# A change to a kernel

A Trainium2 kernel in Tile for eight cores. Each change is traced through the code before it is run; then its result is given, and at the end why.

## The inputs

From the reference program:

~~~python
kernel_name = 'mk_macaron_d1_jaxref_r8_884b83'
~~~

The reference program's inputs, by name, type and shape, before any split over the cores:

~~~text
L0_attn_hidden_states: bfloat16 [8, 512, 128]
L0_attn_Wq: bfloat16 [128, 128]
L0_attn_bq: bfloat16 [128]
L0_attn_Wk: bfloat16 [128, 128]
L0_attn_bk: bfloat16 [128]
L0_attn_Wv: bfloat16 [128, 128]
L0_attn_bv: bfloat16 [128]
L0_attn_Wo: bfloat16 [128, 128]
L0_attn_bo: bfloat16 [128]
L0_attn_memory_keys: bfloat16 [1, 4096, 128]
L0_attn_memory_values: bfloat16 [1, 4096, 128]
L0_attn_memory_age: bfloat16 [1, 4096]
L0_ffn_gate_w: bfloat16 [8, 128]
L0_ffn_expert_bias: bfloat16 [8]
L0_ffn_w_up: bfloat16 [8, 176, 128]
L0_ffn_w_down: bfloat16 [8, 128, 176]
L0_ffn_shared_w_up: bfloat16 [176, 128]
L0_ffn_shared_w_down: bfloat16 [128, 176]
~~~

## The kernel

This version passes the check below. Lines that stand in the diff are not repeated here, as marked.

~~~python
import concourse.tile as tile
from concourse import bass, mybir
from concourse.masks import make_identity
F32 = mybir.dt.float32
BF = mybir.dt.bfloat16
ACTF = mybir.ActivationFunctionType
ALU = mybir.AluOpType
AX = mybir.AxisListType
P = 128
NT = 4
D = 128
NU = 14
MC = 32
SCALE = 128.0 ** -0.5
def input_shard_spec():
    return {"L0_attn_hidden_states": (("core_a", "core_b", "hbm"), None, None)}
# ... lines 17 to 22 stand in the diff
        tc.sbuf_pool(name="work", bufs=2) as wk,
        tc.psum_pool(name="ps", bufs=1) as ps,
    ):
        xt = cst.tile([P, NT, D], BF, name="xt")
        nc.sync.dma_start(out=xt[:], in_=x_in[0].rearrange("(p t) d -> p t d", p=P))
        wuA = cst.tile([P, 8, D], BF, name="wuA")
# ... lines 29 to 345 stand in the diff
                cc.remote_dma_broadcast_einops(ev[i][:].rearrange("p r t d -> p r (t d)"), o3[i][:].rearrange("p t d -> p (t d)"),
                                               remote_sem=cc.sems[i], repeat="R p f -> S p R f")
            for i in range(len(groups)):
                cc.wait_inc(cc.sems[i], 16, acquire=[ev[i][:]])
        of = out.rearrange("r (p t) d -> p r t d", p=P)
        for i, (t0, n) in enumerate(groups):
            nc.sync.dma_start(out=of[:, :, t0:t0 + n, :], in_=ev[i][:])
~~~

## The check

Each version is built for the chip and then run in the instruction-level simulator with its race detector on. The run must end, and the outputs must be finite and agree with the reference within bounds. A version can fail by a data race, a semaphore race, a deadlock, NaN or inf, wrong values, a read of memory that it has not written, or a refusal by the build. The simulator fills memory that was never written with NaN and refuses most reads of bytes that still belong to an earlier tile. Tile gives a tile its slot at its first write; tiles of one tag take their slots in the order in which the code first writes them, while other ready work may be reordered; a deadlock over slots is found when the kernel is built.

## Change 1, to the kernel above

~~~diff
--- before.py
+++ after.py
@@ -17,6 +17,7 @@
 def kernel(tc, ins, outs):
     nc = tc.nc
     out = outs[0]
+    groups = [(0, 2), (2, 2)]
     x_in = ins["L0_attn_hidden_states"]
     with (
         tc.sbuf_pool(name="const", bufs=1) as cst,
@@ -29,317 +30,468 @@
         nc.scalar.dma_start(out=wuA[:], in_=ins["L0_ffn_w_up"][:, 0:128, :].rearrange("e h d -> h e d"))
         gw = cst.tile([8, D], BF, name="gw")
         nc.sync.dma_start(out=gw[:], in_=ins["L0_ffn_gate_w"][:, :])
-        eb = cst.tile([P, 8], BF, name="eb")
-        nc.sync.dma_start(out=eb[:], in_=ins["L0_ffn_expert_bias"][:].unsqueeze(0).to_broadcast([P, 8]))
+        wsu = cst.tile([88, 2, D], BF, name="wsu")
+        nc.sync.dma_start(out=wsu[:], in_=ins["L0_ffn_shared_w_up"].rearrange("(p c) d -> p c d", c=2))
         wuB = cst.tile([P, 4, D], BF, name="wuB")
         nc.gpsimd.memset(wuB[:], 0.0)
         wu2 = ins["L0_ffn_w_up"][:, 128:176, :].rearrange("(k a) h d -> a h k d", a=2)
         for a in range(2):
             nc.scalar.dma_start(out=wuB[64 * a:64 * a + 48, :, :], in_=wu2[a])
-        wsu = cst.tile([88, 2, D], BF, name="wsu")
-        nc.sync.dma_start(out=wsu[:], in_=ins["L0_ffn_shared_w_up"].rearrange("(p c) d -> p c d", c=2))
         wd = cst.tile([P, 8, 176], BF, name="wd")
-        nc.scalar.dma_start(out=wd[:], in_=ins["L0_ffn_w_down"].rearrange("e d h -> d e h"))
+        nc.sync.dma_start(out=wd[:], in_=ins["L0_ffn_w_down"].rearrange("e d h -> d e h"))
         wsd = cst.tile([P, 176], BF, name="wsd")
-        nc.sync.dma_start(out=wsd[:], in_=ins["L0_ffn_shared_w_down"][:, :])
-        wq = cst.tile([P, D], BF, name="wq")
-        nc.sync.dma_start(out=wq[:], in_=ins["L0_attn_Wq"][:, :])
-        bq = cst.tile([P, 1], BF, name="bq")
-        nc.sync.dma_start(out=bq[:], in_=ins["L0_attn_bq"][:].unsqueeze(1))
+        nc.scalar.dma_start(out=wsd[:], in_=ins["L0_ffn_shared_w_down"][:, :])
+        eb = cst.tile([P, 8], BF, name="eb")
+        nc.scalar.dma_start(out=eb[:], in_=ins["L0_ffn_expert_bias"][:].unsqueeze(0).to_broadcast([P, 8]))
         kk = cst.tile([P, MC, D], BF, name="kk")
         nc.sync.dma_start(out=kk[:], in_=ins["L0_attn_memory_keys"][0].rearrange("(p c) d -> p c d", c=MC))
+        wq = cst.tile([P, D], BF, name="wq")
+        bq = cst.tile([P, 1], BF, name="bq")
         wo = cst.tile([P, D], BF, name="wo")
-        nc.sync.dma_start(out=wo[:], in_=ins["L0_attn_Wo"][:, :])
         bo = cst.tile([P, D], BF, name="bo")
-        nc.sync.dma_start(out=bo[:], in_=ins["L0_attn_bo"][:].unsqueeze(0).to_broadcast([P, D]))
         vv = cst.tile([P, MC, 130], BF, name="vv")
-        nc.gpsimd.memset(vv[:, :, 128:130], 1.0)
         nc.sync.dma_start(out=vv[:, :, 0:128], in_=ins["L0_attn_memory_values"][0].rearrange("(p c) d -> p c d", c=MC))
         ident = cst.tile([P, P], BF, name="ident")
         make_identity(nc, ident[:])
+        nc.gpsimd.dma_start(out=wq[:], in_=ins["L0_attn_Wq"][:, :])
+        nc.gpsimd.dma_start(out=wo[:], in_=ins["L0_attn_Wo"][:, :])
+        nc.gpsimd.dma_start(out=bq[:], in_=ins["L0_attn_bq"][:].unsqueeze(1))
+        nc.gpsimd.dma_start(out=bo[:], in_=ins["L0_attn_bo"][:].unsqueeze(0).to_broadcast([P, D]))
+        junk = cst.tile([P, 512], BF, name="junk")
         mhalf = cst.tile([P, NT], F32, name="mhalf")
-        nc.vector.memset(mhalf[:], -0.5)
         avgm = cst.tile([P, P], BF, name="avgm")
-        nc.vector.memset(avgm[:], -SCALE / P)
         cen = cst.tile([P, P], BF, name="cen")
-        nc.gpsimd.tensor_scalar(out=cen[:], in0=ident[:], scalar1=-1.0 / P, scalar2=None, op0=ALU.add)
         ones = cst.tile([P, P], BF, name="ones")
-        nc.vector.memset(ones[:], 1.0)
         selk = cst.tile([64, 9], BF, name="selk")
-        nc.vector.tensor_tensor(out=selk[:], in0=ident[0:64, 0:9], in1=ident[0:64, 9:18], op=ALU.add)
-        nc.vector.tensor_tensor(out=selk[:], in0=selk[:], in1=ident[0:64, 32:41], op=ALU.add)
-        nc.vector.tensor_tensor(out=selk[:], in0=selk[:], in1=ident[0:64, 41:50], op=ALU.add)
         sel = cst.tile([64, 9, P], BF, name="sel")
-        nc.gpsimd.tensor_copy(sel[:], selk[:].unsqueeze(2).to_broadcast([64, 9, P]))
-        rgx = {}
-        for nm in ("f0", "f1", "g0", "g1"):
-            rgx[nm] = cst.tile([P, 2, 2, 32], BF, name="rgx" + nm)
-            nc.gpsimd.memset(rgx[nm][:], 0.0)
-        def mm(o, l, r, start=True, stop=True):
-            nc.tensor.matmul(out=o, lhsT=l, rhs=r, start=start, stop=stop, skip_group_check=True)
-        def tpose(o, i, n=P):
-            nc.tensor.transpose(o, i, ident[0:n, 0:n])
-        def big(name, shape, dt):
-            return ps.tile(shape, dt, name=name, tag="sc", bufs=2)
-        def small(name, shape, dt):
-            return ps.tile(shape, dt, name=name, tag="up", bufs=2)
         gT = cst.tile([P, 8], BF, name="gT")
         S8 = cst.tile([P, 8], F32, name="S8")
         wuT = cst.tile([P, NU, P], BF, name="wuT")
         wdT = cst.tile([P, NU, D], BF, name="wdT")
         wdB = cst.tile([P, 4, 2, 64], BF, name="wdB")
-        nc.gpsimd.memset(wdB[:], 0.0)
         wqT = cst.tile([P, D], BF, name="wqT")
         woT = cst.tile([P, D], BF, name="woT")
         kT = cst.tile([P, MC, P], BF, name="kT")
-        def prep_gate():
-            t0 = small("ptg", [P, 512], BF)
-            tpose(t0[:, 0:8], gw[:], 8)
-            nc.vector.tensor_copy(gT[:], t0[:, 0:8])
-            t1 = small("pts", [P, 8], F32)
-            mm(t1[:], ones[:], gT[:])
-            nc.vector.tensor_copy(S8[:], t1[:])
-        def prep_up():
-            t1 = big("pt", [P, 16, P], BF)
-            for c in range(8):
-                tpose(t1[:, c, :], wuA[:, c, :])
-            for c in range(4):
-                tpose(t1[:, 8 + c, :], wuB[:, c, :])
-            for c in range(2):
-                tpose(t1[:, 12 + c, 0:88], wsu[:, c, :], 88)
-            nc.scalar.copy(wuT[:, 0:8, :], t1[:, 0:8, :])
-            nc.vector.tensor_copy(wuT[:, 12:14, 0:88], t1[:, 12:14, 0:88])
-            nc.vector.tensor_copy(wuT[:, 8:12, :], t1[:, 8:12, :])
-        def prep_down():
-            nc.vector.tensor_copy(wdB[:, :, :, 0:48], wd[:, :, 128:176].rearrange("d (k a) h -> d k a h", a=2))
-            t1 = big("pt", [P, 16, P], BF)
-            wsdf = wsd[:].rearrange("d (p c) -> d c p", c=2)
-            for c in range(8):
-                tpose(t1[:, c, :], wd[:, c, 0:128])
-            for c in range(4):
-                tpose(t1[:, 8 + c, :], wdB[:, c, :, :].rearrange("d a h -> d (a h)"))
-            for c in range(2):
-                tpose(t1[0:88, 12 + c, :], wsdf[:, c, :])
-            tpose(t1[:, 14, :], wq[:])
-            tpose(t1[:, 15, :], wo[:])
-            nc.scalar.copy(wdT[:, 0:8, :], t1[:, 0:8, :])
-            nc.vector.tensor_copy(wdT[:, 8:12, :], t1[:, 8:12, :])
-            nc.vector.tensor_copy(wdT[0:88, 12:14, :], t1[0:88, 12:14, :])
-            nc.vector.tensor_copy(wqT[:], t1[:, 14, :])
-            nc.vector.tensor_copy(woT[:], t1[:, 15, :])
-        def prep_k():
-            for h in range(2):
-                t1 = big("pt", [P, 16, P], BF)
-                for c in range(16):
-                    tpose(t1[:, c, :], kk[:, h * 16 + c, :])
-                nc.vector.tensor_copy(kT[:, h * 16:h * 16 + 8, :], t1[:, 0:8, :])
-                nc.scalar.copy(kT[:, h * 16 + 8:h * 16 + 16, :], t1[:, 8:16, :])
-        def stats(src, n, nm, rs):
+        shift = cst.tile([P, 1], F32, name="shift")
+        RX1 = cst.tile([P, NT, 2, 32], BF, name="RX1")
+        RX2 = {}
+        for i in range(len(groups)):
+            RX2[i] = cst.tile([P, groups[i][1], 2, 32], BF, name=f"RX2_{i}")
+        V, A, G = nc.vector, nc.scalar, nc.gpsimd
+        def mm(o, l, r, start=True, stop=True):
+            nc.tensor.matmul(out=o, lhsT=l, rhs=r, start=start, stop=stop, skip_group_check=True)
+        def tpose(o, i, n=P):
+            nc.tensor.transpose(o, i, ident[0:n, 0:n])
+        def psum(name, shape, dt, tag):
+            return ps.tile(shape, dt, name=name, tag=tag, bufs=2 if tag in ("sc", "up") else 1)
+        qT = {}
+        x1, x1b, x2, o3 = {}, {}, {}, {}
+        def ln_stats(src, n, nm):
             st = wk.tile([P, n, 6], F32, name="st" + nm, tag="st")
             mv = wk.tile([P, n, 2], F32, name="mv" + nm, tag="mv")
-            for t in range(n):
-                nc.vector.bn_stats(st[:, t, :], src[:, t, :])
-            for t in range(n):
-                nc.vector.bn_aggr(mv[:, t, :], st[:, t, :])
-            nc.gpsimd.tensor_scalar(out=rs, in0=mv[:, :, 1:2], scalar1=1e-5, scalar2=None, op0=ALU.add)
-            nc.gpsimd.tensor_tensor(out=rs, in0=rs, in1=mhalf[:, 0:n].unsqueeze(2), op=ALU.pow)
-            return mv
-        def layernorm_T(src, n, nm):
             rs = wk.tile([P, n, 1], F32, name="rs" + nm, tag="rs")
-            mv = stats(src, n, nm, rs[:])
+            for t in range(n):
+                V.bn_stats(st[:, t, :], src[:, t, :])
+            for t in range(n):
+                V.bn_aggr(mv[:, t, :], st[:, t, :])
+            V.tensor_scalar(out=rs[:], in0=mv[:, :, 1:2], scalar1=1e-5, scalar2=None, op0=ALU.add)
+            G.tensor_tensor(out=rs[:], in0=rs[:], in1=mhalf[:, 0:n].unsqueeze(2), op=ALU.pow)
+            return mv, rs
+        def ln_T(src, n, nm, tag):
+            mv, rs = ln_stats(src, n, nm)
+            yield
             xn = wk.tile([P, n, D], BF, name="xn" + nm, tag="xn")
             for t in range(n):
-                nc.vector.tensor_scalar(out=xn[:, t, :], in0=src[:, t, :], scalar1=mv[:, t, 0:1], scalar2=rs[:, t, :],
-                                        op0=ALU.subtract, op1=ALU.mult)
-            pt = small("xp" + nm, [P, n, P], BF)
+                V.tensor_scalar(out=xn[:, t, :], in0=src[:, t, :], scalar1=mv[:, t, 0:1], scalar2=rs[:, t, :],
+                                op0=ALU.subtract, op1=ALU.mult)
+            yield
+            pt = psum("xp" + nm, [P, n, P], BF, tag)
             for t in range(n):
                 tpose(pt[:, t, :], xn[:, t, :])
             xT = wk.tile([P, n * P], BF, name="xT" + nm, tag="xT")
-            nc.vector.tensor_copy(xT[:].rearrange("p (t k) -> p t k", t=n), pt[:])
-            return xT
-        def ffn(src, n, nm, exact, act_share):
+            V.tensor_copy(xT[:].rearrange("p (t k) -> p t k", t=n), pt[:])
+            yield xT
+        def pre(i):
+            n = groups[i][1]
             N = n * P
-            rg = wk.tile([P, n, 9], F32, name="rg" + nm, tag="rg")
-            RX = rgx[nm]
-            lg = None
-            if exact:
-                pt = small("xp" + nm, [P, n, P], BF)
-                for t in range(n):
-                    tpose(pt[:, t, :], src[:, t, :])
-                xT = wk.tile([P, N], BF, name="xT" + nm, tag="xT")
-                nc.vector.tensor_copy(xT[:].rearrange("p (t k) -> p t k", t=n), pt[:])
-                mv = stats(src, n, nm, rg[:, :, 8:9])
-                xcp = small("xc" + nm, [P, N], F32)
-                mm(xcp[:], cen[:], xT[:])
-                xc = wk.tile([P, N], F32, name="xcs" + nm, tag="xcs")
-                nc.scalar.copy(xc[:], xcp[:])
-            else:
-                xT = layernorm_T(src, n, nm)
-                xc = xT
-            lg = small("lg" + nm, [P, n, 8], F32)
+            nm = f"a{i}"
+            xT = None
+            for xT in ln_T(x1[i], n, nm, "dn"):
+                yield
+            qp = psum("qp" + nm, [P, N], F32, "dn")
+            mm(qp[:], wqT[:], xT[:])
+            qT[i] = wk.tile([P, N], BF, name="qT" + nm, tag="qT")
+            V.tensor_scalar(out=qT[i][:], in0=qp[:], scalar1=bq[:, 0:1], scalar2=None, op0=ALU.add)
+            yield
+        def make_shift(i):
+            sp = psum("smp", [P, 512], F32, "sc")
+            mm(sp[:], qT[i][:, 0:P], kT[:, 0:4, :].rearrange("p a b -> p (a b)"))
+            mx = wk.tile([P, 1], BF, name="mx", tag="mx")
+            V.reduce_max(mx[:], sp[:], axis=AX.X)
+            mp = psum("mp", [P, 1], F32, "dn")
+            mm(mp[:], avgm[:], mx[:])
+            V.tensor_copy(shift[:], mp[:])
+        def att(i):
+            n = groups[i][1]
+            N = n * P
+            nm = f"a{i}"
+            per = 1024 // N
+            S = MC // per
+            av = None
+            prs = {}
+            for s in range(S + 2):
+                if s < S:
+                    sc = psum("sc" + nm, [P, per, N], F32, "sc")
+                    for j in range(per):
+                        mm(sc[:, j, :], kT[:, s * per + j, :], qT[i][:])
+                    prs[s] = wk.tile([P, per, N], BF, name="pr" + nm, tag="pr", bufs=4)
+                    A.activation(out=prs[s][:], in_=sc[:], func=ACTF.Exp, bias=shift[:, 0:1], scale=SCALE)
+                if s >= 2:
+                    if av is None:
+                        av = psum("av" + nm, [P, n, 129], F32, "av")
+                    for j in range(per):
+                        c = (s - 2) * per + j
+                        for t in range(n):
+                            mm(av[:, t, :], prs[s - 2][:, j, t * P:(t + 1) * P], vv[:, c, 0:129], start=(c == 0 and t == 0), stop=(c == MC - 1))
+                yield
+            rc = wk.tile([P, n, 1], F32, name="rc" + nm, tag="rc")
+            V.reciprocal(rc[:], av[:, :, 128:129])
+            mo = wk.tile([P, n, D], BF, name="mo" + nm, tag="mo")
+            V.tensor_tensor(out=mo[:], in0=av[:, :, 0:128], in1=rc[:].to_broadcast([P, n, D]), op=ALU.mult)
+            yield
+            mp2 = psum("mT" + nm, [P, n, P], BF, "av")
+            for t in range(n):
+                tpose(mp2[:, t, :], mo[:, t, :])
+            moT = wk.tile([P, n, P], BF, name="moT" + nm, tag="moT")
+            V.tensor_copy(moT[:], mp2[:])
+            yield
+            op = psum("op" + nm, [P, n, D], F32, "av")
+            for t in range(n):
+                mm(op[:, t, :], moT[:, t, :], woT[:])
+            x2[i] = cst.tile([P, n, D], F32, name=f"x2_{i}")
+            V.tensor_tensor(out=x2[i][:], in0=op[:], in1=x1b[i][:], op=ALU.add)
+            yield
+        def gate2(i, act):
+            n = groups[i][1]
+            N = n * P
+            nm = f"g{i}"
+            xT = None
+            for xT in ln_T(x2[i], n, nm, "up"):
+                yield None
+            lg = psum("lg" + nm, [P, n, 8], F32, "up")
             for t in range(n):
                 mm(lg[:, t, :], xT[:, t * P:(t + 1) * P], gT[:])
             th = wk.tile([P, n, 8], F32, name="th" + nm, tag="th")
-            if exact:
-                nl = wk.tile([P, n, 8], F32, name="nl" + nm, tag="nl")
-                for t in range(n):
-                    nc.vector.scalar_tensor_tensor(out=nl[:, t, :], in0=S8[:], scalar=mv[:, t, 0:1], in1=lg[:, t, :],
-                                                   op0=ALU.mult, op1=ALU.subtract)
-                nc.vector.tensor_tensor(out=nl[:], in0=nl[:], in1=rg[:, :, 8:9].to_broadcast([P, n, 8]), op=ALU.mult)
-                nc.scalar.activation(out=th[:], in_=nl[:], func=ACTF.Tanh, scale=-0.5)
-            else:
-                nc.scalar.activation(out=th[:], in_=lg[:], func=ACTF.Tanh, scale=0.5)
+            A.activation(out=th[:], in_=lg[:], func=ACTF.Tanh, scale=0.5)
+            yield None
             sg = wk.tile([P, n, 8], F32, name="sg" + nm, tag="sg")
-            nc.vector.tensor_scalar(out=sg[:], in0=th[:], scalar1=0.5, scalar2=0.5, op0=ALU.mult, op1=ALU.add)
+            V.tensor_scalar(out=sg[:], in0=th[:], scalar1=0.5, scalar2=0.5, op0=ALU.mult, op1=ALU.add)
             bi = wk.tile([P, n, 8], F32, name="bi" + nm, tag="bi")
-            nc.vector.tensor_tensor(out=bi[:], in0=sg[:], in1=eb[:].unsqueeze(1).to_broadcast([P, n, 8]), op=ALU.add)
-            if exact:
-                nc.vector.tensor_tensor(out=sg[:], in0=sg[:], in1=rg[:, :, 8:9].to_broadcast([P, n, 8]), op=ALU.mult)
+            V.tensor_tensor(out=bi[:], in0=sg[:], in1=eb[:].unsqueeze(1).to_broadcast([P, n, 8]), op=ALU.add)
             m8 = wk.tile([P, n, 8], F32, name="m8" + nm, tag="m8")
             for t in range(n):
-                nc.vector.max(out=m8[:, t, :], in_=bi[:, t, :])
-            if exact:
-                for t in range(n):
-                    nc.vector.scalar_tensor_tensor(out=rg[:, t, 0:8], in0=bi[:, t, :], scalar=m8[:, t, 1:2], in1=sg[:, t, :],
-                                                   op0=ALU.is_ge, op1=ALU.mult)
-                rb = rg[:].unsqueeze(2).to_broadcast([P, n, 2, 9])
-                nc.vector.tensor_copy(RX[:, :, :, 0:9], rb)
-                nc.vector.tensor_tensor(out=RX[:, :, :, 9:18], in0=rb, in1=RX[:, :, :, 0:9], op=ALU.subtract)
-            else:
-                for t in range(n):
-                    nc.vector.scalar_tensor_tensor(out=RX[:, t, :, 0:8], in0=bi[:, t, :].unsqueeze(1).to_broadcast([P, 2, 8]),
-                                                   scalar=m8[:, t, 1:2], in1=sg[:, t, :].unsqueeze(1).to_broadcast([P, 2, 8]),
-                                                   op0=ALU.is_ge, op1=ALU.mult)
-            gp = small("gp" + nm, [64, N], BF)
-            for t in range(n):
-                tpose(gp[:, t * P:(t + 1) * P], RX[:, t, :, :].rearrange("p a b -> p (a b)"))
-            gT2 = wk.tile([64, N], BF, name="gT2" + nm, tag="gT2")
-            nc.vector.tensor_copy(gT2[:], gp[:])
-            def bcast(o, e):
-                i = 32 * (e % 2)
-                mm(o, sel[i:i + 32, e, :], gT2[i:i + 32, :])
-            if exact:
-                xs = wk.tile([P, N], BF, name="xs" + nm, tag="xs")
-                b = small("bs" + nm, [P, N], F32)
-                bcast(b[:], 8)
-                nc.vector.tensor_tensor(out=xs[:], in0=b[:], in1=xc[:], op=ALU.mult)
-            else:
-                xs = xT
+                V.max(out=m8[:, t, :], in_=bi[:, t, :])
+            for t in range(n):
+                V.scalar_tensor_tensor(out=RX2[i][:, t, :, 0:8], in0=bi[:, t, :].unsqueeze(1).to_broadcast([P, 2, 8]),
+                                       scalar=m8[:, t, 1:2], in1=sg[:, t, :].unsqueeze(1).to_broadcast([P, 2, 8]),
+                                       op0=ALU.is_ge, op1=ALU.mult)
+            yield None
+            gp = psum("gp" + nm, [64, N], BF, "up")
+            for t in range(n):
+                tpose(gp[:, t * P:(t + 1) * P], RX2[i][:, t, :, :].rearrange("p a b -> p (a b)"))
+            gr = wk.tile([64, N], BF, name="gr" + nm, tag="gr")
+            V.tensor_copy(gr[:], gp[:])
+            yield (xT[:], xT[:], gr[:])
+        def ffn(nm, n, xs, xc, gr, utag, act_relu, pool_sq, fin):
+            N = n * P
+            U = 512 // N
             xg = wk.tile([P, 8, N], BF, name="xg" + nm, tag="xg")
             h = wk.tile([P, NU, N], BF, name="h" + nm, tag="h")
+            dn = None
+            todo, sqs = [], []
             cnt = [0]
-            def evac(u, lo, rows):
-                r = wk.tile([P, 2, N], BF, name="r" + nm, tag="r", bufs=3)
+            nd = [0]
+            def bcast(o, e):
+                r0 = 32 * (e % 2)
+                mm(o, sel[r0:r0 + 32, e, :], gr[r0:r0 + 32, :])
+            def evac(u, lo, m, rows):
+                r = wk.tile([P, m, N], BF, name="r" + nm, tag="r", bufs=4)
                 k = cnt[0]
                 cnt[0] += 1
-                if act_share and k % 2 == 0:
-                    nc.scalar.activation(out=r[0:rows], in_=u[0:rows], func=ACTF.Relu)
+                on_act = k in act_relu
+                if on_act:
+                    A.activation(out=r[0:rows], in_=u[0:rows], func=ACTF.Relu)
                 else:
-                    nc.vector.tensor_scalar(out=r[0:rows], in0=u[0:rows], scalar1=0.0, scalar2=None, op0=ALU.max)
-                nc.vector.tensor_tensor(out=h[0:rows, lo:lo + 2, :], in0=r[0:rows], in1=r[0:rows], op=ALU.mult)
-            us = small("us" + nm, [P, 2, N], F32)
+                    V.tensor_scalar(out=r[0:rows], in0=u[0:rows], scalar1=0.0, scalar2=None, op0=ALU.max)
+                def sq():
+                    (G if k in pool_sq else V).tensor_tensor(out=h[0:rows, lo:lo + m, :], in0=r[0:rows], in1=r[0:rows], op=ALU.mult)
+                if on_act or k in pool_sq:
+                    sqs.append(sq)
+                else:
+                    sq()
+                todo.append((lo, m, rows))
+            def flush_sq():
+                while sqs:
+                    sqs.pop(0)()
+            def downs(keep):
+                nonlocal dn
+                while len(todo) > keep:
+                    lo, m, rows = todo.pop(0)
+                    if dn is None:
+                        dn = psum("dn" + nm, [P, n, D], F32, "dn")
+                    for c in range(lo, lo + m):
+                        for t in range(n):
+                            mm(dn[:, t, :], h[0:rows, c, t * P:(t + 1) * P], wdT[0:rows, c, :], start=(nd[0] == 0), stop=(nd[0] == NU * n - 1))
+                            nd[0] += 1
+            if xs is None:
+                xst = wk.tile([P, N], BF, name="xs" + nm, tag="xs")
+                b = psum("bs" + nm, [P, N], F32, "up")
+                bcast(b[:], 8)
+                V.tensor_tensor(out=xst[:], in0=b[:], in1=xc, op=ALU.mult)
+                xs = xst[:]
+            Q = 8 // (2 * U)
+            def scale(q):
+                E0 = 2 * U * q
+                xq = xg[:, E0:E0 + 2 * U, :].rearrange("p (j i) n -> p i j n", i=2)
+                bt = [psum(f"b{k}" + nm, [P, U, N], F32, "up") for k in range(2)]
+                for j in range(U):
+                    for k in range(2):
+                        bcast(bt[k][:, j, :], E0 + 2 * j + k)
+                for k in range(2):
+                    V.tensor_tensor(out=xq[:, k], in0=bt[k][:], in1=xc.unsqueeze(1).to_broadcast([P, U, N]), op=ALU.mult)
+            scale(0)
+            us = psum("us" + nm, [P, 2, N], F32, utag)
             for c in range(2):
-                mm(us[0:88, c, :], wuT[:, 12 + c, 0:88], xs[:])
-            evac(us, 12, 88)
-            for q in range(2):
-                bt = [small(f"b{q}{i}" + nm, [P, 2, N], F32) for i in range(2)]
-                for j in range(2):
-                    for i in range(2):
-                        bcast(bt[i][:, j, :], 4 * q + 2 * j + i)
-                xq = xg[:, 4 * q:4 * q + 4, :].rearrange("p (j i) n -> p i j n", i=2)
-                for i in range(2):
-                    nc.vector.tensor_tensor(out=xq[:, i], in0=bt[i][:], in1=xc[:].unsqueeze(1).to_broadcast([P, 2, N]), op=ALU.mult)
-                for c in range(4 * q, 4 * q + 4, 2):
-                    u = small("u" + nm, [P, 2, N], F32)
-                    for k in range(2):
+                mm(us[0:88, c, :], wuT[:, 12 + c, 0:88], xs)
+            evac(us, 12, 2, 88)
+            yield
+            for q in range(Q):
+                E0 = 2 * U * q
+                for c in range(E0, E0 + 2 * U, U):
+                    u = psum("u" + nm, [P, U, N], F32, utag)
+                    for k in range(U):
                         mm(u[:, k, :], wuT[:, c + k, :], xg[:, c + k, :])
-                    evac(u, c, P)
-                u = small("v" + nm, [P, 2, N], F32)
-                for k in range(2):
-                    m = 2 * q + k
+                    flush_sq()
+                    evac(u, c, U, P)
+                    downs(2)
+                    yield
+                if q + 1 < Q:
+                    scale(q + 1)
+                u = psum("v" + nm, [P, U, N], F32, utag)
+                for k in range(U):
+                    m = E0 // 2 + k
                     for a in range(2):
                         mm(u[64 * a:64 * a + 64, k, :], wuT[:, 8 + m, 64 * a:64 * a + 64], xg[:, 2 * m + a, :])
-                evac(u, 8 + 2 * q, P)
-            dn = ps.tile([P, n, D], F32, name="dn" + nm, tag="dn", bufs=1)
-            order = [12, 13, 0, 1, 2, 3, 8, 9, 4, 5, 6, 7, 10, 11]
-            for j, c in enumerate(order):
-                rows = 88 if c >= 12 else P
-                for t in range(n):
-                    mm(dn[:, t, :], h[0:rows, c, t * P:(t + 1) * P], wdT[0:rows, c, :], start=(j == 0 and t == 0), stop=(j == NU - 1))
-            return dn
-        shift = cst.tile([P, 1], F32, name="shift")
-        def attn(x1, n, nm, make_shift):
-            N = n * P
-            xT = layernorm_T(x1, n, nm)
-            qp = small("qp" + nm, [P, N], F32)
-            mm(qp[:], wqT[:], xT[:])
-            qT = wk.tile([P, N], BF, name="qT" + nm, tag="qT")
-            nc.vector.tensor_scalar(out=qT[:], in0=qp[:], scalar1=bq[:, 0:1], scalar2=None, op0=ALU.add)
-            if make_shift:
-                sp = big("smp", [P, 512], F32)
-                mm(sp[:], qT[:, 0:P], kT[:, 0:4, :].rearrange("p a b -> p (a b)"))
-                mx = wk.tile([P, 1], BF, name="mx", tag="mx")
-                nc.vector.reduce_max(mx[:], sp[:], axis=AX.X)
-                mp = small("mp", [P, 1], F32)
-                mm(mp[:], avgm[:], mx[:])
-                nc.vector.tensor_copy(shift[:], mp[:])
-            av = ps.tile([P, n, 129], F32, name="av" + nm, tag="av", bufs=1)
-            per = 1024 // N
-            for s in range(MC // per):
-                sc = big("sc" + nm, [P, per, N], F32)
-                for j in range(per):
-                    mm(sc[:, j, :], kT[:, s * per + j, :], qT[:])
-                pr = wk.tile([P, per, N], BF, name="pr" + nm, tag="pr", bufs=3)
-                nc.scalar.activation(out=pr[:], in_=sc[:], func=ACTF.Exp, bias=shift[:, 0:1], scale=SCALE)
-                for j in range(per):
-                    c = s * per + j
-                    for t in range(n):
-                        mm(av[:, t, :], pr[:, j, t * P:(t + 1) * P], vv[:, c, 0:129], start=(c == 0 and t == 0), stop=(c == MC - 1))
-            rc = wk.tile([P, n, 1], F32, name="rc" + nm, tag="rc")
-            nc.vector.reciprocal(rc[:], av[:, :, 128:129])
-            mo = wk.tile([P, n, D], BF, name="mo" + nm, tag="mo")
-            nc.vector.tensor_tensor(out=mo[:], in0=av[:, :, 0:128], in1=rc[:].to_broadcast([P, n, D]), op=ALU.mult)
-            mp2 = ps.tile([P, n, P], BF, name="mT" + nm, tag="av", bufs=1)
-            for t in range(n):
-                tpose(mp2[:, t, :], mo[:, t, :])
-            moT = wk.tile([P, n, P], BF, name="moT" + nm, tag="moT")
-            nc.vector.tensor_copy(moT[:], mp2[:])
-            op = ps.tile([P, n, D], F32, name="op" + nm, tag="av", bufs=1)
-            for t in range(n):
-                mm(op[:, t, :], moT[:, t, :], woT[:])
-            return op
-        groups = [(0, 2), (2, 2)]
-        x1 = {}
-        x1b = {}
-        x2 = {}
-        o3 = {}
-        def run_ffn1(i):
+                flush_sq()
+                evac(u, 8 + E0 // 2, U, P)
+                downs(2)
+                yield
+            flush_sq()
+            while todo:
+                downs(len(todo) - 1)
+                if todo:
+                    yield
+            fin(dn)
+            yield
+        def fin1(i):
             t0, n = groups[i]
-            dn = ffn(xt[:, t0:t0 + n, :], n, f"f{i}", True, i == 0)
-            x1[i] = cst.tile([P, n, D], F32, name=f"x1_{i}")
-            nc.vector.scalar_tensor_tensor(out=x1[i][:], in0=dn[:], scalar=0.5, in1=xt[:, t0:t0 + n, :], op0=ALU.mult, op1=ALU.add)
-            x1b[i] = cst.tile([P, n, D], F32, name=f"x1b_{i}")
-            nc.gpsimd.tensor_tensor(out=x1b[i][:], in0=x1[i][:], in1=bo[:].unsqueeze(1).to_broadcast([P, n, D]), op=ALU.add)
-        def run_attn(i):
-            t0, n = groups[i]
-            op = attn(x1[i], n, f"a{i}", i == 0)
-            x2[i] = cst.tile([P, n, D], F32, name=f"x2_{i}")
-            nc.vector.tensor_tensor(out=x2[i][:], in0=op[:], in1=x1b[i][:], op=ALU.add)
-        def run_ffn2(i):
-            t0, n = groups[i]
-            dn = ffn(x2[i], n, f"g{i}", False, i == 1)
-            o3[i] = cst.tile([P, n, D], BF, name=f"o3_{i}")
-            nc.vector.scalar_tensor_tensor(out=o3[i][:], in0=dn[:], scalar=0.5, in1=x2[i][:], op0=ALU.mult, op1=ALU.add)
-        prep_gate()
-        prep_up()
-        prep_down()
-        run_ffn1(0)
-        prep_k()
-        run_ffn1(1)
-        run_attn(0)
-        run_attn(1)
-        run_ffn2(0)
-        run_ffn2(1)
+            def f(dn):
+                x1[i] = cst.tile([P, n, D], F32, name=f"x1_{i}")
+                V.scalar_tensor_tensor(out=x1[i][:], in0=dn[:], scalar=0.5, in1=xt[:, t0:t0 + n, :], op0=ALU.mult, op1=ALU.add)
+                x1b[i] = cst.tile([P, n, D], F32, name=f"x1b_{i}")
+                G.tensor_tensor(out=x1b[i][:], in0=x1[i][:], in1=bo[:].unsqueeze(1).to_broadcast([P, n, D]), op=ALU.add)
+            return f
+        def fin2(i):
+            n = groups[i][1]
+            def f(dn):
+                o3[i] = cst.tile([P, n, D], BF, name=f"o3_{i}")
+                V.scalar_tensor_tensor(out=o3[i][:], in0=dn[:], scalar=0.5, in1=x2[i][:], op0=ALU.mult, op1=ALU.add)
+            return f
+        def run(*gens):
+            live = [list(g) if isinstance(g, tuple) else [g, 1] for g in gens]
+            while live:
+                for g in list(live):
+                    for _ in range(g[1]):
+                        try:
+                            next(g[0])
+                        except StopIteration:
+                            live.remove(g)
+                            break
+        def step(g, k=1):
+            for _ in range(k):
+                try:
+                    next(g)
+                except StopIteration:
+                    return
+        ET = mybir.EngineType
+        with tc.manual_schedule(engines={ET.PE, ET.Activation, ET.DVE, ET.Pool}):
+            V.memset(junk[:], 1.0)
+            V.memset(mhalf[:], -0.5)
+            V.memset(avgm[:], -SCALE / P)
+            V.memset(ones[:], 1.0)
+            V.memset(RX1[:], 0.0)
+            G.memset(wdB[:], 0.0)
+            for i in RX2:
+                G.memset(RX2[i][:], 0.0)
+            G.memset(vv[:, :, 128:130], 1.0)
+            V.tensor_tensor(out=selk[:], in0=ident[0:64, 0:9], in1=ident[0:64, 9:18], op=ALU.add)
+            V.tensor_scalar(out=cen[:], in0=ident[:], scalar1=-1.0 / P, scalar2=None, op0=ALU.add)
+            V.tensor_tensor(out=selk[:], in0=selk[:], in1=ident[0:64, 32:41], op=ALU.add)
+            V.tensor_tensor(out=selk[:], in0=selk[:], in1=ident[0:64, 41:50], op=ALU.add)
+            A.copy(sel[:], selk[:].unsqueeze(2).to_broadcast([64, 9, P]))
+            wm = psum("wm", [P, 512], F32, "dn")
+            for k in range(4):
+                mm(wm[:], junk[:, 0:P], junk[:])
+            xp = psum("xp", [P, NT, P], BF, "up")
+            for t in range(NT):
+                tpose(xp[:, t, :], xt[:, t, :])
+            mv, rs = None, None
+            st = wk.tile([P, NT, 6], F32, name="st1", tag="st1")
+            mv = wk.tile([P, NT, 2], F32, name="mv1", tag="mv1")
+            rg = wk.tile([P, NT, 9], F32, name="rg1", tag="rg1")
+            for t in range(NT):
+                V.bn_stats(st[:, t, :], xt[:, t, :])
+            for t in range(NT):
+                V.bn_aggr(mv[:, t, :], st[:, t, :])
+            V.tensor_scalar(out=rg[:, :, 8:9], in0=mv[:, :, 1:2], scalar1=1e-5, scalar2=None, op0=ALU.add)
+            G.tensor_tensor(out=rg[:, :, 8:9], in0=rg[:, :, 8:9], in1=mhalf[:].unsqueeze(2), op=ALU.pow)
+            xT1 = cst.tile([P, NT * P], BF, name="xT1")
+            V.tensor_copy(xT1[:].rearrange("p (t k) -> p t k", t=NT), xp[:])
+            t0 = psum("ptg", [P, 512], BF, "up")
+            tpose(t0[:, 0:8], gw[:], 8)
+            V.tensor_copy(gT[:], t0[:, 0:8])
+            xcp = psum("xcp", [P, NT * P], F32, "av")
+            mm(xcp[:], cen[:], xT1[:])
+            xc1 = cst.tile([P, NT * P], F32, name="xc1")
+            A.copy(xc1[:], xcp[:])
+            t1 = psum("pts", [P, 8], F32, "up")
+            mm(t1[:], ones[:], gT[:])
+            V.tensor_copy(S8[:], t1[:])
+            lg = psum("lg1", [P, NT, 8], F32, "up")
+            for t in range(NT):
+                mm(lg[:, t, :], xT1[:, t * P:(t + 1) * P], gT[:])
+            nl = wk.tile([P, NT, 8], F32, name="nl1", tag="nl1")
+            V.tensor_tensor(out=nl[:], in0=S8[:].unsqueeze(1).to_broadcast([P, NT, 8]), in1=mv[:, :, 0:1].to_broadcast([P, NT, 8]), op=ALU.mult)
+            V.tensor_tensor(out=nl[:], in0=lg[:], in1=nl[:], op=ALU.subtract)
+            rsb = rg[:, :, 8:9].to_broadcast([P, NT, 8])
+            pu = psum("pu", [P, 16, P], BF, "sc")
+            for c in range(8):
+                tpose(pu[:, c, :], wuA[:, c, :])
+            for c in range(2):
+                tpose(pu[:, 12 + c, 0:88], wsu[:, c, :], 88)
+            for c in range(4):
+                tpose(pu[:, 8 + c, :], wuB[:, c, :])
+            V.tensor_tensor(out=nl[:], in0=nl[:], in1=rsb, op=ALU.mult)
+            th = wk.tile([P, NT, 8], F32, name="th1", tag="th1")
+            A.activation(out=th[:], in_=nl[:], func=ACTF.Tanh, scale=0.5)
+            A.copy(wuT[:, 0:8, :], pu[:, 0:8, :])
+            sg = wk.tile([P, NT, 8], F32, name="sg1", tag="sg1")
+            V.tensor_scalar(out=sg[:], in0=th[:], scalar1=0.5, scalar2=0.5, op0=ALU.mult, op1=ALU.add)
+            bi = wk.tile([P, NT, 8], F32, name="bi1", tag="bi1")
+            V.tensor_tensor(out=bi[:], in0=sg[:], in1=eb[:].unsqueeze(1).to_broadcast([P, NT, 8]), op=ALU.add)
+            V.tensor_tensor(out=sg[:], in0=sg[:], in1=rsb, op=ALU.mult)
+            m8 = wk.tile([P, NT, 8], F32, name="m81", tag="m81")
+            for t in range(NT):
+                V.max(out=m8[:, t, :], in_=bi[:, t, :])
+            V.tensor_tensor(out=bi[:], in0=bi[:], in1=m8[:, :, 1:2].to_broadcast([P, NT, 8]), op=ALU.is_ge)
+            V.tensor_tensor(out=rg[:, :, 0:8], in0=bi[:], in1=sg[:], op=ALU.mult)
+            rb = rg[:].unsqueeze(2).to_broadcast([P, NT, 2, 9])
+            V.tensor_copy(RX1[:, :, :, 0:9], rb)
+            V.tensor_tensor(out=RX1[:, :, :, 9:18], in0=rb, in1=RX1[:, :, :, 0:9], op=ALU.subtract)
+            gp = psum("gp1", [64, NT * P], BF, "up")
+            for t in range(NT):
+                tpose(gp[:, t * P:(t + 1) * P], RX1[:, t, :, :].rearrange("p a b -> p (a b)"))
+            gr1 = cst.tile([64, NT * P], BF, name="gr1")
+            V.tensor_copy(gr1[:], gp[:])
+            V.tensor_copy(wuT[:, 12:14, 0:88], pu[:, 12:14, 0:88])
+            V.tensor_copy(wuT[:, 8:12, :], pu[:, 8:12, :])
+            G.tensor_copy(wdB[:, :, :, 0:48], wd[:, :, 128:176].rearrange("d (k a) h -> d k a h", a=2))
+            def prep_down():
+                pd = psum("pd", [P, 16, P], BF, "sc")
+                wsdf = wsd[:].rearrange("d (p c) -> d c p", c=2)
+                for c in range(8):
+                    tpose(pd[:, c, :], wd[:, c, 0:128])
+                A.copy(wdT[:, 0:8, :], pd[:, 0:8, :])
+                for c in range(2):
+                    tpose(pd[0:88, 12 + c, :], wsdf[:, c, :])
+                for c in range(4):
+                    tpose(pd[:, 8 + c, :], wdB[:, c, :, :].rearrange("d a h -> d (a h)"))
+                V.tensor_copy(wdT[0:88, 12:14, :], pd[0:88, 12:14, :])
+                V.tensor_copy(wdT[:, 8:12, :], pd[:, 8:12, :])
+            def prep_k():
+                tq = psum("ptq", [P, 2, P], BF, "av")
+                tpose(tq[:, 0, :], wq[:])
+                tpose(tq[:, 1, :], wo[:])
+                A.copy(wqT[:], tq[:, 0, :])
+                A.copy(woT[:], tq[:, 1, :])
+                for hh in range(2):
+                    pk = psum("pk", [P, 16, P], BF, "sc")
+                    for k in range(2):
+                        for c in range(8):
+                            tpose(pk[:, 8 * k + c, :], kk[:, hh * 16 + 8 * k + c, :])
+                        o = kT[:, hh * 16 + 8 * k:hh * 16 + 8 * k + 8, :]
+                        if k == 0:
+                            V.tensor_copy(o, pk[:, 0:8, :])
+                        else:
+                            A.copy(o, pk[:, 8:16, :])
+                        yield
+            def f1(i, utag, act_relu, pool_sq):
+                t0, n = groups[i]
+                cs = slice(t0 * P, (t0 + n) * P)
+                return ffn(f"f{i}", n, None, xc1[:, cs], gr1[:, cs], utag, act_relu, pool_sq, fin1(i))
+            ALL = set(range(20))
+            g0 = f1(0, "up", ALL, {1, 4})
+            step(g0, 1)
+            prep_down()
+            run(g0, (prep_k(), 1))
+            p0 = pre(0)
+            f1b = f1(1, "up", {0, 1, 2}, {1, 4})
+            run(p0, (f1b, 1)) if False else None
+            step(p0, 1)
+            step(f1b, 1)
+            step(p0, 1)
+            step(f1b, 1)
+            step(p0, 2)
+            make_shift(0)
+            step(f1b, 1)
+            a0 = att(0)
+            step(a0, 1)
+            for k in range(5):
+                step(a0, 1)
+                step(f1b, 2)
+            step(f1b, 20)
+            p1 = pre(1)
+            for k in range(4):
+                step(a0, 1)
+                step(p1, 1)
+            a1 = att(1)
+            step(a1, 2)
+            step(a0, 20)
+            z0 = None
+            gg = gate2(0, None)
+            for k in range(20):
+                try:
+                    z0 = next(gg) or z0
+                except StopIteration:
+                    break
+                if k % 2:
+                    step(a1, 1)
+            f2a = ffn("g0", groups[0][1], z0[0], z0[1], z0[2], "up", {0}, {1, 4}, fin2(0))
+            for k in range(4):
+                step(a1, 1)
+                step(f2a, 2)
+            step(a1, 20)
+            gg = gate2(1, None)
+            z1 = None
+            for k in range(20):
+                try:
+                    z1 = next(gg) or z1
+                except StopIteration:
+                    break
+                step(f2a, 1)
+            step(f2a, 30)
+            f2b = ffn("g1", groups[1][1], z1[0], z1[1], z1[2], "sc", ALL, {1, 4}, fin2(1))
+            step(f2b, 40)
         ev = [cst.tile([P, 8, n, D], BF, name=f"ev{i}") for i, (t0, n) in enumerate(groups)]
         with tc.collective(replica_groups=[list(range(8))], shared_outs=[e[:] for e in ev], sems=len(groups)) as cc:
             for i in range(len(groups)):
~~~

### Trace

1. The diff, in order.
 - Head: `groups = [(0, 2), (2, 2)]` moves to the top.
 - Loads: `wd` goes to `nc.sync`, `wsd` and `eb` to `nc.scalar`, `wq`, `wo`, `bq`, `bo` to `nc.gpsimd`. The ones columns of `vv` move later.
 - Constants: new `junk`, `RX1`, `RX2_0/1`, `xT1`, `xc1`, `gr1`. Their memsets move into the manual block.
 - Helpers become generators: `ln_T`, `pre`, `att`, `gate2`, `ffn`, with `step`/`run` interleaving them. PSUM tags are `sc` (2), `up` (2), `dn` (1), `av` (1).
 - The first gate is computed once over NT=4 tiles.
 - `tc.manual_schedule` fixes code order on PE, Activation, DVE and Pool.
 - Output and collective lines are untouched.

2. PSUM space. `sc` holds `[P,16,P]` bf16 or 1024 fp32, 4 KiB or 2 banks, twice: 4 banks. `up` is at most `[P,2,256]` fp32, 1 bank, twice: 2 banks. `dn` holds `wm` `[P,512]` fp32: 1. `av` holds `xcp` `[P,512]` fp32: 1. The total is 8 banks, exactly the 16 KiB per partition. Each matmul output is at most 512 fp32 and stays in one bank; `sc[:, j, :]` is 256 fp32, so j=0,1 and j=2,3 each fill one bank. SBUF growth is a few KiB, small beside the capacity.

3. With code order fixed on four engines, does any tile need a slot whose old tenant still has accesses later in the code? That could deadlock. Tag `dn`, one slot, goes first. `wm` has four matmuls and no reader. `dnf0` starts at the third evacuation of `g0`; `run(g0, (prep_k(), 1))` ends with `fin1(0)` reading it. Then `pre(0)` has four yields: stats, xn, transposes, `qT`. The steps go p0, f1b, p0, f1b, p0 twice: f1b has made 2 evacuations, and `downs(2)` pops only above two, so `dnf1` does not exist yet. `xpa0`, `qpa0` and `mp` come and go. The next `step(f1b, 1)` makes the third evacuation and opens `dnf1`, after `mp` was copied to `shift`. Five trips of two steps exhaust f1b (nine yields), so `fin1(1)` precedes `p1`. `dng0` opens after `p1`; `dng1` after `step(f2a, 30)`. Tag `dn` closes.

4. Tag `av`, one slot, shared by two attention generators. `xcp` is copied to `xc1`, and `ptq` is copied to `wqT`, `woT`. For a0, `per = 4`, `S = 8`, so s runs 0..9. Steps: 1 + 5 + 4 = 10, thus s=0..9 are done before `a1` starts. `step(a1, 2)` emits s=0,1, and `av` opens only at `if s >= 2`. `step(a0, 20)` then emits `mo`, `mT`, `moT`, `op`, `x2[0]`. In the `gate2(0)` loop a1 steps at k=1, 3, 5, that is s=2, 3, 4, with the slot free. Four more steps give s=5..8, then the rest. One step fewer to a0 would also have been legal; two more to a1 first would not. It holds as written.

5. Tag `up`, two slots. Opening order: `xp`, `ptg`, `pts`, `lg1`, `gp1`, then `bs`. `pts` takes the slot of `xp`, whose copy to `xT1` stands earlier; `lg1` follows `ptg`'s copy to `gT`; `gp1` follows `pts`'s copy to `S8`; `bs` follows the `nl` subtraction that reads `lg1`. In `scale`, `b0` and `b1` both open, and both reads follow at once. Every `u` is read by its relu inside `evac`; a deferred `sq` reads only `r`. `gate2(0)` ends before f2a begins. `gate2(1)` begins after eight f2a steps, when only one `downs` and `fin` remain, none using `up`.

6. Tag `sc`, two slots: `pu`, `pd`, two `pk`, `smp`, the scores, then `u` of f2b. `pu` is last read by `V.tensor_copy(wuT[:, 8:12, :], ...)`, before `prep_down`. The others are read where they are made. No cycle appears.

7. SBUF work tags. `pr` has four slots: written at s, read at s+2, so three are live; a1 opens its first after a0's `prs[7]` was read at s=9. `r` has four and each is squared by the next flush. `xT` cycles a0, a1, g0, g1; `xTg1` takes the slot of a1, while f2a keeps g0's. `xg`, `h` and `mv` alternate after their users end.

8. Is an `h` chunk ever read before its deferred square? At evacuation k, `flush_sq()` has already issued squares up to k-1, and `downs(2)` pops chunks up to k-2. The last two follow the final `flush_sq()`. Evacuations are 12-13, 0-1, 2-3, 8-9, 4-5, 6-7, 10-11: seven pairs, all 14 chunks. `nd` reaches 27 = NU*n-1 at the last matmul.

9. Accumulation bits. The Trainium skill's PSUM page says `first_mm` clears the bank's bits over the written quadrants. `dn` uses `start=(nd[0] == 0)`, only on the very first matmul, so tile t=1 overwrites first and adds later. `av` uses `c == 0 and t == 0` likewise. `scale`, `lg` and `qp` do not accumulate. Closed.

10. Who writes before the first read? `junk`, `mhalf`, `avgm`, `ones`, `RX1` are memset at block start; `RX2_0/1` and `wdB` on Pool. `selk` is complete before `A.copy(sel[:], ...)`. `vv[:, :, 128:130]` is memset before attention. `wdT` is written by `prep_down`, emitted after one step of g0, before any `downs`. `wdT[0:88, 12:14]` and `wuT[:, 12:14, 0:88]` are read only over those extents. `kT`, `wqT`, `woT` are complete when `run` returns. `x1[1]`, `x2[0]` and `x2[1]` are set before their generators look them up.

11. Operands. Pool receives only SBUF, such as `r`, `h`, `rg`, `x1`, `bo`, `wdB`. This respects the PSUM page's rule that GpSimd has no PSUM access. `V.tensor_tensor(out=nl[:], in0=lg[:], in1=nl[:]...)` has one PSUM input, as do the `bt` products. All two-input DVE instructions start in quadrant 0.

12. Values of the joint gate. The old `nl` was S8·mean − lg with tanh scale −0.5; the new one is lg − S8·mean with +0.5: equal. `bi` is formed from `sg` before `sg` is multiplied by `rsb`. The mask `is_ge` against the second maximum, then times `sg`, equals the old fused form. Columns 9:18 hold the residual of 0:9, which `selk` sums; row 8 carries rs for `xs`. Column slices `cs` are 0:256 and 256:512. `shift` is made once from group 0, as it was.

13. Weighing. No fault was met. Riskiest is the single `av` slot under interleaved attentions; `step(a1, 2)` with `if s >= 2`, followed by `step(a0, 20)`, closes it. The remaining doubt is the internal conduct of `tc.manual_schedule`, which the printed lines do not show. The forecast is a pass.

Verdict before the run: it passes the check (chance of passing: 86 in 100).

### Result

The version passed the check.

## Why change 1 passed

A near version deadlocked:

~~~text
concourse.bass_interp.DeadlockException: Deadlock detected!
Tile mTa1_956 (needed by I-957, InstMatmult from kernel.py::84) is waiting for a slot of tag 'dn' of pool 'ps' (bufs=1); all of that tag's slots are held by dng0_860.
If the tiles on a line above must be live at the same time, raise bufs= for their tag or give some of them another tag.
Core 0, ins I-958, InstMatmult from kernel.py::84 deadlocked waiting for instruction I-957, InstMatmult from kernel.py::84 to start in instruction I-958
Core 0, ins I-960, InstTensorCopy from kernel.py::166 deadlocked waiting for instruction I-958, InstMatmult from kernel.py::84 to complete in instruction I-960
[cut]
~~~

From that version to this one:

~~~diff
--- before.py
+++ after.py
@@ -160,5 +160,5 @@
             V.tensor_tensor(out=mo[:], in0=av[:, :, 0:128], in1=rc[:].to_broadcast([P, n, D]), op=ALU.mult)
             yield
-            mp2 = psum("mT" + nm, [P, n, P], BF, "dn")
+            mp2 = psum("mT" + nm, [P, n, P], BF, "av")
             for t in range(n):
                 tpose(mp2[:, t, :], mo[:, t, :])
@@ -166,5 +166,5 @@
             V.tensor_copy(moT[:], mp2[:])
             yield
-            op = psum("op" + nm, [P, n, D], F32, "dn")
+            op = psum("op" + nm, [P, n, D], F32, "av")
             for t in range(n):
                 mm(op[:, t, :], moT[:, t, :], woT[:])
~~~

The tightest place is the tail of the second attention, which is emitted while the second FFN of group 0 is one step short of its end. That FFN has nine yields. `step(f2a, 2)`, run four times, takes eight, so `dng0` (opened at the third) still lacks its last `downs` and `fin2(0)`. Then `step(a1, 20)` emits `mo`, the transposes, `moT` and `op`. Here `mp2 = psum("mT" + nm, [P, n, P], BF, "av")` takes the slot of `ava1`, whose last readers, the reciprocal and the multiply into `mo`, stand earlier. `op` follows `moT`'s copy in the same slot.

The near version had "dn" in both lines. Its message says `mTa1_956`, needed by I-957, waits for the slot held by `dng0_860`. PE keeps code order there, and the matmuls that finish `dng0` come after `step(a1, 20)`, so they stand behind I-957. I-958 and the copy I-960 (likely `moT`) wait in turn. `opa1` in "dn" would face the same holder (not run alone).

The deciding rule comes from the settled slot order and the message: under a fixed engine order, a one-slot tag's next tile must not be written ahead of work on the same engine that frees the previous one.

On a chip. No chip run of this version is shown, and a pass in the simulator leaves that open.

The trace in hindsight. The forecast was right. Step 4 decided it: it puts `mT` and `op` in `av`, opens a1's `av` at `s >= 2` after `step(a0, 20)`, and recounts correctly (a0 ten steps; a1 at s=2, 3, 4, then 5 to 8). Step 3 lists the `dn` tenants without them, and step 5 has f2a's eight of nine steps right. The trace did not join these two facts to say why `dn` would fail there. 

Steps 3 and 13 rested on `tc.manual_schedule` fixing code order, whose body is not printed. The near version's message supports that for PE; the pass closes the doubt for this build and its simulator run only.

To carry over. When hand-interleaved generators share a one-slot PSUM tag under a fixed engine order, count their yields and check at each tile's first write that the previous holder's last matmul and reader are already emitted.
